# A change to a kernel

A Trainium2 kernel in Tile. Each change is traced through the code before it is run; then its result is given, and at the end why.

## The inputs

The reference program's inputs, by name, type and shape:

~~~text
x: float32 [16, 128, 512]
ctx_1024: float32 [16, 2048, 512]
L0_xattn_wq: float32 [512, 512]
L0_xattn_bq: float32 [512]
L0_xattn_wk: float32 [512, 512]
L0_xattn_bk: float32 [512]
L0_xattn_wv: float32 [512, 512]
L0_xattn_bv: float32 [512]
L0_xattn_wo: float32 [512, 512]
L0_xattn_bo: float32 [512]
L0_attn_in_proj_w: float32 [2048, 512]
L0_attn_conv_w: float32 [1024, 4]
L0_attn_conv_b: float32 [1024]
L0_attn_x_proj_w: float32 [64, 1024]
L0_attn_dt_proj_w: float32 [1024, 32]
L0_attn_dt_proj_b: float32 [1024]
L0_attn_A_log: float32 [1024, 16]
L0_attn_D: float32 [1024]
L0_attn_out_proj_w: float32 [512, 1024]
L0_attn_mlp_w1: float32 [2048, 512]
L0_attn_mlp_b1: float32 [2048]
L0_attn_mlp_w2: float32 [512, 2048]
L0_attn_mlp_b2: float32 [512]
L0_attn_norm1_w: float32 [512]
L0_ffn_cond: float32 [4, 2048, 256]
L0_ffn_mask: float32 [4, 2048]
L0_ffn_W_shared: float32 [512, 512]
L0_ffn_W_expert: float32 [512, 512]
L0_ffn_W_gate: float32 [512, 7]
L0_ffn_bias: float32 [512]
~~~

## The kernel

This version passes the check below. Parts that the changes do not touch are left out, as marked.

~~~python
from contextlib import ExitStack
import concourse.bass as bass
import concourse.tile as tile
from concourse import mybir
from concourse._compat import with_exitstack
from concourse.masks import make_identity
FP = mybir.dt.float32
AF = mybir.ActivationFunctionType
ALU = mybir.AluOpType
AX = mybir.AxisListType
PSUM = bass.MemoryType.PSUM
DRAM = bass.MemoryType.DRAM
P = 128
B, NQ, D, S = 16, 128, 512, 2048
H, HD = 16, 32
KC = D // P
SB = S // 512
DI, DS, DTR = 1024, 16, 32
EC = DI // P
DFF = 2048
FC = DFF // P
GB = 2
GT = GB * NQ
MB = 2
MT = MB * NQ
NE = 7
NH = 4
@with_exitstack
def perceiver_layer(ctx: ExitStack, tc: tile.TileContext, a: dict, out: bass.AP):
    nc = tc.nc
    const = ctx.enter_context(tc.tile_pool(name="const", bufs=1))
    dram = ctx.enter_context(tc.tile_pool(name="dram", bufs=1, space=DRAM))
    ident = const.tile([P, P], FP, tag="ident", name="ident")
    make_identity(nc, ident)
    def const_in(name, shape):
        t = const.tile(shape, FP, tag=name, name=name)
        nc.gpsimd.dma_start(t, a[name])
        return t
    def row_in(pool, name):
        t = pool.tile([P, D], FP, tag=name, name=name)
        nc.gpsimd.dma_start(t, a[name].partition_broadcast(P))
        return t
    x1d = dram.tile([B, NQ, D], FP, tag="x1d", name="x1d")
    zd = dram.tile([B, NQ, D], FP, tag="zd", name="zd")
    bcd = dram.tile([B // GB, 2 * DS, GT], FP, tag="bcd", name="bcd")
    mv = const.tile([P, B, 2], FP, tag="mv", name="mv")
    rstd = const.tile([P, B], FP, tag="rstd", name="rstd")
    mvz = const.tile([P, B, 2], FP, tag="mvz", name="mvz")
    def moments(pool, dst, src):
        st = pool.tile([P, 6], FP, tag="st", name="st", bufs=4)
        nc.vector.bn_stats(st, src)
        nc.vector.bn_aggr(dst, st)
    def mean_square(pool, dst, m):
        n = m.shape[1]
        nc.vector.tensor_tensor(dst, m[:, :, 0], m[:, :, 0], ALU.mult)
        nc.vector.tensor_tensor(dst, dst, m[:, :, 1], ALU.add)
    def inv_sqrt(pool, dst, src, eps):
        n = src.shape[1]
        v, y, t = (pool.tile([P, MB], FP, tag=k, name=k)[:, 0:n] for k in ("rv", "ry", "rt"))
        nc.vector.tensor_scalar_add(v, src, eps)
        nc.scalar.activation(y, v, AF.Ln)
        nc.scalar.activation(y, y, AF.Exp, scale=-0.5)
        nc.vector.tensor_tensor(t, y, y, ALU.mult)
        nc.vector.tensor_tensor(t, t, v, ALU.mult)
        nc.vector.tensor_scalar(t, t, -0.5, 1.5, ALU.mult, ALU.add)
        nc.vector.tensor_tensor(dst, y, t, ALU.mult)
    NG = B // GB
    NU = B * SB * 4
    LAG = 22
    NF = B // MB
    with ExitStack() as es:
        acon = es.enter_context(tc.tile_pool(name="acon", bufs=1))
        keep = es.enter_context(tc.tile_pool(name="keep", bufs=2))
        ssm = es.enter_context(tc.tile_pool(name="ssm", bufs=2))
        psum = es.enter_context(tc.tile_pool(name="psum", bufs=1, space=PSUM))
        att = es.enter_context(ExitStack())
        pool = att.enter_context(tc.tile_pool(name="att", bufs=2))
        es.enter_context(tc.manual_schedule())
        def acon_in(name, shape, src=None):
            t = acon.tile(shape, FP, tag=name, name=name)
            nc.gpsimd.dma_start(t, a[name] if src is None else src)
            return t
        banks = [psum.tile([P, 512], FP, tag=f"s{j}", name=f"bank{j}") for j in range(4)]
        avp = psum.tile([P, 4, P], FP, tag="av", name="avp")
        hst = [psum.tile([P, NH // 2, GT], FP, tag=f"h{i}", name=f"hst{i}") for i in range(2)]
        kvp = psum.tile([P, 512], FP, tag="kv", name="kvp")
        wk = pool.tile([P, KC, 512], FP, tag="wk", name="wk", bufs=1)
        wv = pool.tile([P, KC, 512], FP, tag="wv", name="wv", bufs=1)
# ... lines 89 to 91 left out
        bo = row_in(acon, "bo")
        scale = float(HD) ** -0.5
        nc.vector.tensor_scalar_mul(bq, bq, scale)
        ctx_t, kts, vts, qts, prs, pts, avs, stats, xts, wq_t, wo_t = ({} for _ in range(11))
        def heads(ps):
            return ps.rearrange("p (k q) -> p k q", q=P)
        def load_ctx(g):
            t = pool.tile([P, KC, 512], FP, tag="ctx", name=f"ctx{g}")
            nc.sync.dma_start(t, a["ctxT"][g // SB, g % SB])
            ctx_t[g] = t
        def load_w(i, b):
            t = keep.tile([P, KC, 512], FP, tag="wqo", name=f"wqo{i}_{b}", bufs=1)
            nc.sync.dma_start(t, a["wqkvo"][i])
            return t
        def load_x(b):
            t = keep.tile([P, D], FP, tag="x", name=f"x{b}", bufs=6)
            nc.sync.dma_start(t, a["x"][b])
            xts[b] = t
        def split(u):
            return u // 16, u // 4 % 4, u % 4
        def k_mm(u):
            hg = u % 4
            for kc in range(KC):
                nc.tensor.matmul(
                    kvp,
                    wk[:, kc, hg * P : (hg + 1) * P],
                    ctx_t[u // 4][:, kc, :],
                    start=(kc == 0),
                    stop=(kc == KC - 1),
                )
        def k_out(u):
            hg = u % 4
            t = pool.tile([P, 512], FP, tag="kt", name=f"kt{u}")
            nc.vector.tensor_scalar(t, kvp, bk[:, hg : hg + 1], None, ALU.add)
            kts[u] = t
        def v_mm(u):
            hg = u % 4
            for c in range(4):
                for kc in range(KC):
                    nc.tensor.matmul(
                        kvp[:, c * P : (c + 1) * P],
                        ctx_t[u // 4][:, kc, c * P : (c + 1) * P],
                        wv[:, kc, hg * P : (hg + 1) * P],
                        start=(kc == 0),
                        stop=(kc == KC - 1),
                    )
        def v_out(u):
            t = pool.tile([P, 512], FP, tag="v", name=f"v{u}", bufs=3)
            nc.scalar.copy(t, kvp)
            vts[u] = t
        def scores(u):
            b, sb, hg = split(u)
            for j in range(4):
                rows = slice(j * HD, (j + 1) * HD)
                nc.tensor.matmul(
                    banks[j], qts[b][rows, hg, :], kts[u][rows, :], start=True, stop=True
                )
            del kts[u]
        def maxima(u):
            b, sb, hg = split(u)
            for j in range(4):
                nc.vector.tensor_reduce(
                    stats[b][0][j][:, sb, hg : hg + 1], banks[j], AX.X, ALU.max, negate=True
                )
        def exps(u):
            b, sb, hg = split(u)
            nm, sm = stats[b]
            pr = pool.tile([P, 4, 512], FP, tag="pr", name=f"pr{u}", bufs=1)
# ... lines 160 to 169 left out
        def turn(u, i):
            ps = heads(banks[i])
            for j in range(4):
                nc.tensor.transpose(ps[:, j, :], prs[u][:, j, i * P : (i + 1) * P], ident)
            pT = pool.tile([P, 4, P], FP, tag="pT", name="pT", bufs=4)
            if i % 2 == 0:
                nc.vector.tensor_copy(pT, ps)
            else:
                nc.scalar.copy(pT, ps)
            pts[u, i] = pT
        def weighted(u):
# ... lines 181 to 193 left out
            if hg == 3:
                t = keep.tile([P, 4, P], FP, tag="avs", name=f"avs{b}_{sb}", bufs=5)
                nc.scalar.copy(t, avp)
                avs[b, sb] = t
        def normal(b):
# ... lines 199 to 201 left out
            xn = pool.tile([P, D], FP, tag="xn", name="xn", bufs=1)
# ... lines 203 to 207 left out
            nm = [keep.tile([P, SB, 4], FP, tag=f"nm{j}", name=f"nm{b}_{j}") for j in range(4)]
            sm = keep.tile([P, SB, H], FP, tag="sm", name=f"sm{b}")
            stats[b] = nm, sm
        def turned(b, ps):
            xn = xts.pop((b, "n"))
            for kc in range(KC):
                nc.tensor.transpose(heads(ps)[:, kc, :], xn[:, kc * P : (kc + 1) * P], ident)
            xnT = pool.tile([P, KC, P], FP, tag="xnT", name="xnT", bufs=1)
            nc.vector.tensor_copy(xnT, heads(ps))
            xts[b, "t"] = xnT
        def queries(b, ps):
# ... lines 219 to 229 left out
            qT = pool.tile([P, KC, P], FP, tag="qT", name=f"qT{b}")
# ... lines 231 to 239 left out
        def joined(b):
            parts, sm = stats[b]
            nm = keep.tile([P, SB, H], FP, tag="nm", name=f"nm{b}")
# ... lines 243 to 247 left out
            lo = keep.tile([P, 1, H], FP, tag="lo", name="lo")
# ... lines 249 to 257 left out
        def spread_out(b, sb):
            fx = keep.tile([P, H, HD], FP, tag="fx", name="fx")
            nc.gpsimd.tensor_copy(fx, stats[b][:, sb, :].unsqueeze(2).to_broadcast([P, H, HD]))
            fxs[b, sb] = fx.rearrange("p h d -> p (h d)")
        def scaled(b, sb, ps):
            fx = fxs.pop((b, sb))
            for hg in range(4):
                nc.tensor.transpose(heads(ps)[:, hg, :], fx[:, hg * P : (hg + 1) * P], ident)
            t = avs.pop((b, sb))
            if sb == 0:
                aT = keep.tile([P, KC, P], FP, tag="aT", name="aT", bufs=1)
                avs[b] = aT
                nc.vector.tensor_tensor(aT, t, heads(ps), ALU.mult)
            else:
                nc.vector.tensor_tensor(t, t, heads(ps), ALU.mult)
                nc.gpsimd.tensor_tensor(avs[b], avs[b], t, ALU.add)
        def attended(b, ps):
            aT, wo, x = avs.pop(b), wo_t.pop(b), xts[b]
            for kc in range(KC):
                nc.tensor.matmul(
                    ps, aT[:, kc, :], wo[:, kc, :], start=(kc == 0), stop=(kc == KC - 1)
                )
            nc.vector.tensor_tensor(x, x, ps, ALU.add)
            nc.sync.dma_start(x1d[b], x)
            moments(keep, mv[:, b, :], x)
            inv_sqrt(keep, rstd[:, b : b + 1], mv[:, b, 1:2], 1e-5)
# ... lines 284 to 291 left out
        def bt(t):
            return t.rearrange("p (b t) -> p b t", b=GB)
        def load_win(g, i):
            t = ssm.tile([P, KC, P], FP, tag="ws", name=f"win{g}_{i}", bufs=4)
            nc.sync.dma_start(t, a["win"][i // 4][:, :, (i % 4) * P : (i % 4 + 1) * P])
            wts_in[g, i] = t
        def load_wout(g, i, ec):
            t = ssm.tile([P, KC, P], FP, tag="ws", name=f"wout{g}_{i}_{ec}", bufs=4)
            nc.sync.dma_start(t.rearrange("p a b -> p (a b)"), a["wout"][:, ec, :])
            wts_in[g, i, ec] = t.rearrange("p a b -> p (a b)")
        def normed(b):
            x = xts[b]
            nc.vector.tensor_scalar(
                x, x, mv[:, b, 0:1], rstd[:, b : b + 1], ALU.subtract, ALU.mult
            )
        def z_turned(b, ps):
            g, i = divmod(b, GB)
            if i == 0:
                zTs[g] = ssm.tile([P, KC, GT], FP, tag="zT", name=f"zT{g}", bufs=1)
            for kc in range(KC):
                nc.tensor.transpose(heads(ps)[:, kc, :], xts[b][:, kc * P : (kc + 1) * P], ident)
            nc.scalar.copy(zTs[g][:, :, i * NQ : (i + 1) * NQ], heads(ps))
        def in_proj(g, i, ps):
            w = wts_in.pop((g, i))
            for kc in range(KC):
                nc.tensor.matmul(
                    ps, w[:, kc, :], zTs[g][:, kc, :], start=(kc == 0), stop=(kc == KC - 1)
                )
        def x_part(g, ec, ps):
            ps = ps[:, 0:GT]
            in_proj(g, ec, ps)
            t = ssm.tile([P, GT], FP, tag="xa", name=f"xa{g}_{ec}", bufs=10)
# ... lines 324 to 326 left out
            for k in (2, 1, 0):
                s = 3 - k
                nc.vector.scalar_tensor_tensor(
                    bt(t)[:, :, s:],
                    bt(ps)[:, :, 0 : NQ - s],
                    convw[:, ec, k : k + 1],
                    bt(t)[:, :, s:],
                    ALU.mult,
                    ALU.add,
                )
            xas[g, ec] = t
        def z_part(g, ec, ps):
            ps = ps[:, 0:GT]
            in_proj(g, EC + ec, ps)
            t = ssm.tile([P, GT], FP, tag="zs", name=f"zs{g}_{ec}", bufs=16)
            nc.scalar.copy(t, ps)
            zss[g, ec] = t
        def silus(g, ts):
            for ec in range(EC):
                nc.scalar.activation(ts[g, ec], ts[g, ec], AF.Silu)
            nc.scalar.preload_act_table_set("natural_log_exp_and_others")
        def x_proj(g, ps):
            ps = ps[0 : DTR + 2 * DS, 0:GT]
            for ec in range(EC):
                nc.tensor.matmul(
                    ps, xproj[:, ec, :], xas[g, ec], start=(ec == 0), stop=(ec == EC - 1)
                )
            xd = ssm.tile([DTR + 2 * DS, GT], FP, tag="xd", name=f"xd{g}")
            nc.vector.tensor_copy(xd, ps)
            nc.sync.dma_start(bcd[g], xd[DTR:, :])
            xds[g] = xd
        def load_bc(g, q):
            for base in (0, DS):
                t = ssm.tile([P, NH, GT], FP, tag="bc", name=f"bc{g}_{q}_{base}", bufs=8)
                rows = bcd[g, base + q * NH : base + (q + 1) * NH, :]
                nc.sync.dma_start(
                    t.rearrange("p n t -> p (n t)"),
                    rows.rearrange("n t -> (n t)").partition_broadcast(P),
                )
                bcs[g, q, base > 0] = t
        def dt_first(g, ec, ps):
            ps = ps[:, 0:GT]
            nc.tensor.matmul(
                ps, dtproj[:, ec * P : (ec + 1) * P], xds[g][0:DTR, :], start=True, stop=True
            )
            e = ssm.tile([P, GT], FP, tag="e", name="e", bufs=1)
            nc.scalar.activation(e, ps, AF.Abs, bias=dtb[:, ec : ec + 1])
            nc.scalar.activation(e, e, AF.Exp, scale=-1.0)
            dt = ssm.tile([P, GT], FP, tag="dt", name="dt")
            nc.vector.tensor_scalar(dt, ps, dtb[:, ec : ec + 1], 0.0, ALU.add, ALU.max)
            u = ssm.tile([P, GT], FP, tag="u", name="u", bufs=1)
            nc.gpsimd.tensor_scalar(u, e, 1.0, 1.0, ALU.mult, ALU.add)
            dts[g, ec] = dt, e, u
        def dt_second(g, ec):
            dt, e, u = dts[g, ec]
            nc.vector.scalar_tensor_tensor(e, u, 1.0, e, ALU.subtract, ALU.subtract)
            nc.scalar.activation(u, u, AF.Ln)
            nc.gpsimd.tensor_tensor(dt, dt, e, ALU.subtract)
            nc.gpsimd.tensor_tensor(dt, dt, u, ALU.add)
            dx = ssm.tile([P, GT], FP, tag="dx", name="dx")
            nc.gpsimd.tensor_tensor(dx, dt, xas[g, ec], ALU.mult)
            dts[g, ec] = dt, dx
        def inputs(g, r):
# ... lines 390 to 392 left out
            for i in range(2):
                w = ssm.tile([P, NH // 2, GT], FP, tag="w", name=f"w{i}", bufs=6)
# ... lines 395 to 401 left out
        def anew(i):
            nc.vector.memset(hst[i].rearrange("p n (b t) -> p (n b) t", b=GB)[:, :, 0:1], 0.0)
        def decays(g, r, i):
# ... lines 405 to 414 left out
            if q == 0 and i == 1:
                y = ssm.tile([P, GT], FP, tag="y", name="y")
                nc.scalar.activation(y, xas[g, ec], AF.Copy, scale=dskip[:, ec : ec + 1])
                ys[g, ec] = y
        def scan(g, r, i):
# ... lines 420 to 431 left out
            elif (q, i) == (0, 1):
                s = ssm.tile([P, 2, GT], FP, tag="ysum", name="ysum", bufs=1)
# ... lines 434 to 438 left out
            if (q, i) == (3, 1):
# ... lines 440 to 442 left out
                nc.gpsimd.tensor_tensor(y, y, s[:, 1, :], ALU.add)
                nc.gpsimd.tensor_tensor(zss[g, ec], y, zss[g, ec], ALU.mult)
                del ysum[g, ec], xas[g, ec], dts[g, ec]
        def projected(g, i, ps):
            b = g * GB + i
            x = xts.pop(b)
            for ec in range(EC):
                nc.tensor.matmul(
                    ps,
                    zss[g, ec][:, i * NQ : (i + 1) * NQ],
                    wts_in.pop((g, i, ec)),
                    start=(ec == 0),
                    stop=(ec == EC - 1),
                )
                if ec + 4 < EC:
                    load_wout(g, i, ec + 4)
            nc.vector.tensor_tensor(x, x, ps, ALU.add)
            moments(keep, mvz[:, b, :], x)
            if b // MB == NF - 1:
                xrs[b] = x
            else:
                nc.sync.dma_start(zd[b], x)
            done.add(b)
        fpool, fcs, xrs, hss, mTs, fTs, accs, stage, done = [], {}, {}, {}, {}, {}, {}, {}, set()
        wfs, turn_of = {}, [0]
        def open_ffn():
            p = es.enter_context(tc.tile_pool(name="ffn", bufs=1))
            fpool.append(p)
            def put_in(name, src, shape):
                t = p.tile(shape, FP, tag=name, name=name)
                nc.gpsimd.dma_start(t, src)
                fcs[name] = t
            put_in("normw", a["normw"].partition_broadcast(P), [P, D])
            put_in("b1", a["b1"], [P, FC])
            put_in("b2", a["b2"].partition_broadcast(P), [P, D])
            put_in("wg", a["wg"], [P, KC, NE])
            put_in("fbias", a["fbias"].partition_broadcast(P), [P, D])
            put_in("wsh", a["wsh"], [P, KC, D])
        def load_wex():
            fcs["wex"] = keep.tile([P, KC, D], FP, tag="wqo", name="wex", bufs=1)
            nc.sync.dma_start(fcs["wex"], a["wex"])
        def bank():
            t = (banks[0], banks[1], avp.rearrange("p k q -> p (k q)"), kvp)[turn_of[0] % 4]
            turn_of[0] += 1
            return t
        def seqs(m):
            return [(i, m * MB + i) for i in range(MB)]
        def load_wf(m, k, q):
            for i in range(2):
                t = fpool[0].tile([P, 1024], FP, tag="wf", name=f"wf{m}_{k}_{q}_{i}", bufs=4)
                if k == 1:
                    t = t.rearrange("p (a b) -> p a b", b=256)
                    nc.sync.dma_start(t, a["w1"][q][:, :, i * 256 : (i + 1) * 256])
                else:
                    t = t.rearrange("p (a b) -> p a b", b=512)
                    nc.sync.dma_start(t, a["w2"][:, q * 4 + i * 2 : q * 4 + i * 2 + 2, :])
                wfs[m, k, q, i] = t
        def load_z(m):
            for i, b in seqs(m):
                assert b in done
                xrs[b] = fpool[0].tile([P, D], FP, tag="xr", name=f"xr{b}", bufs=4)
                nc.sync.dma_start(xrs[b], zd[b])
        def load_x1(m):
            for i, b in seqs(m):
                t = keep.tile([P, H, HD], FP, tag="fx", name=f"x1_{b}")
                stage[b, "x1"] = t.rearrange("p h d -> p (h d)")
                nc.sync.dma_start(stage[b, "x1"], x1d[b])
        def small(name, shape):
            return fpool[0].tile(shape, FP, tag=name, name=name, bufs=2)
        def z_norm(m):
            ms, r = small("ms", [P, MB]), small("rz", [P, MB])
            mean_square(keep, ms, mvz[:, m * MB : (m + 1) * MB, :])
            inv_sqrt(keep, r, ms, 1e-6)
            for i, b in seqs(m):
                nc.vector.scalar_tensor_tensor(
                    xrs[b], xrs[b], r[:, i : i + 1], fcs["normw"], ALU.mult, ALU.mult
                )
        def turned_in(src, b, key):
            ps = bank()
            for kc in range(KC):
                nc.tensor.transpose(heads(ps)[:, kc, :], src[:, kc * P : (kc + 1) * P], ident)
            stage[b, key] = ps
        def turned_out(m, key, dst):
            t = fpool[0].tile([P, KC, MT], FP, tag=key, name=f"{key}{m}")
            dst[m] = t
            for i, b in seqs(m):
                copy = nc.vector.tensor_copy if i else nc.scalar.copy
                copy(t[:, :, i * NQ : (i + 1) * NQ], heads(stage.pop((b, key))))
        def hidden(m, q):
            if q == 0:
                turn_of[0] += 2
            ps = [bank(), bank()]
            for j in range(4):
                w = wfs[m, 1, q, j // 2]
                for kc in range(KC):
                    nc.tensor.matmul(
                        ps[j // 2][:, j % 2 * MT : (j % 2 + 1) * MT],
                        w[:, kc, j % 2 * P : (j % 2 + 1) * P],
                        mTs[m][:, kc, :],
                        start=(kc == 0),
                        stop=(kc == KC - 1),
                    )
            stage[m, q] = ps
        def gelus(m, q):
            ps = stage.pop((m, q))
            t = fpool[0].tile([P, 4, MT], FP, tag="hs", name=f"hs{m}_{q}", bufs=4)
            for j in range(4):
                fc = q * 4 + j
                nc.scalar.activation(
                    t[:, j, :],
                    ps[j // 2][:, j % 2 * MT : (j % 2 + 1) * MT],
                    AF.Gelu,
                    bias=fcs["b1"][:, fc : fc + 1],
                )
            nc.scalar.preload_act_table_set("natural_log_exp_and_others")
            hss[m, q] = t
        def second(m, q):
            if q == 0:
                accs[m] = [bank(), bank()]
            for j in range(4):
                for i in range(MB):
                    nc.tensor.matmul(
                        accs[m][i],
                        hss[m, q][:, j, i * NQ : (i + 1) * NQ],
                        wfs[m, 2, q, j // 2][:, j % 2, :],
                        start=(q == 0 and j == 0),
                        stop=(q == 3 and j == 3),
                    )
        def with_b2(m):
            for i, b in seqs(m):
                nc.gpsimd.tensor_tensor(xrs[b], xrs[b], fcs["b2"], ALU.add)
        def mlp_sum(m):
            mv2 = small("mv2", [P, MB, 2])
            for i, b in seqs(m):
                nc.vector.tensor_tensor(xrs[b], xrs[b], accs[m][i], ALU.add)
                moments(keep, mv2[:, i, :], xrs[b])
            r, ms = small("r2", [P, MB]), small("ms", [P, MB])
            mean_square(keep, ms, mv2)
            inv_sqrt(keep, r, ms, 1e-6)
            stage[m, "r2"] = r
        def mlp_norm(m):
            mv3, r, r3 = small("mv3", [P, MB, 2]), stage.pop((m, "r2")), small("r3", [P, MB])
            for i, b in seqs(m):
                nc.vector.scalar_tensor_tensor(
                    xrs[b], xrs[b], r[:, i : i + 1], fcs["normw"], ALU.mult, ALU.mult
                )
                nc.vector.tensor_tensor(xrs[b], xrs[b], stage.pop((b, "x1")), ALU.add)
                moments(keep, mv3[:, i, :], xrs[b])
            inv_sqrt(keep, r3, mv3[:, :, 1], 1e-5)
            stage[m, "r3"] = mv3, r3
        def flat_tile(name):
            return keep.tile([P, 4, P], FP, tag="avs", name=name, bufs=5).rearrange(
                "p a b -> p (a b)"
            )
        def last_norm(m):
            mv3, r3 = stage.pop((m, "r3"))
            for i, b in seqs(m):
                xf = flat_tile(f"xf{b}")
                nc.vector.tensor_scalar(
                    xf, xrs[b], mv3[:, i, 0:1], r3[:, i : i + 1], ALU.subtract, ALU.mult
                )
                nc.gpsimd.tensor_tensor(xrs[b], xrs[b], fcs["fbias"], ALU.add)
                stage[b, "xf"] = xf
        def gate(m):
            ps = bank()[:, 0 : MB * 8].rearrange("p (i e) -> p i e", e=8)[:, :, 0:NE]
            for i in range(MB):
                for kc in range(KC):
                    nc.tensor.matmul(
                        ps[:, i, :],
                        fTs[m][:, kc, i * NQ : (i + 1) * NQ],
                        fcs["wg"][:, kc, :],
                        start=(kc == 0),
                        stop=(kc == KC - 1),
                    )
            stage[m, "g"] = ps
        def gated(m):
            pg = stage.pop((m, "g"))
            gm, gs = small("gm", [P, MB, 1]), small("gs", [P, MB, 1])
            sc, top = small("sc", [P, MB, 8]), small("top", [P, MB, 8])
            nc.vector.tensor_reduce(gm, pg, AX.X, ALU.max)
            nc.vector.memset(sc, 0.0)
            nc.vector.tensor_tensor(
                sc[:, :, 0:NE], pg, gm.to_broadcast([P, MB, NE]), ALU.subtract
            )
            nc.scalar.activation(sc[:, :, 0:NE], sc[:, :, 0:NE], AF.Exp)
            nc.vector.tensor_reduce(gs, sc[:, :, 0:NE], AX.X, ALU.add)
            nc.vector.reciprocal(gs, gs)
            nc.vector.tensor_tensor(
                sc[:, :, 0:NE], sc[:, :, 0:NE], gs.to_broadcast([P, MB, NE]), ALU.mult
            )
            for i in range(MB):
                nc.vector.max(top[:, i, :], sc[:, i, :])
            nc.vector.tensor_tensor(gs, top[:, :, 0:1], top[:, :, 1:2], ALU.add)
            nc.vector.reciprocal(gs, gs)
            nc.vector.tensor_tensor(
                top[:, :, 0:2], top[:, :, 0:2], gs.to_broadcast([P, MB, 2]), ALU.mult
            )
            nc.vector.tensor_tensor(gs, top[:, :, 0:1], top[:, :, 1:2], ALU.add)
            stage[m, "gs"] = gs
        def experts(m, i):
            b = m * MB + i
            ps = [bank(), bank()]
            for t, w in zip(ps, (fcs["wex"], fcs["wsh"])):
                for kc in range(KC):
                    nc.tensor.matmul(
                        t,
                        fTs[m][:, kc, i * NQ : (i + 1) * NQ],
                        w[:, kc, :],
                        start=(kc == 0),
                        stop=(kc == KC - 1),
                    )
            stage[b, "e"] = ps
        def result(m, i):
            b = m * MB + i
            pe, psh = stage.pop((b, "e"))
            r = flat_tile(f"res{b}")
            nc.vector.scalar_tensor_tensor(
                r, pe, stage[m, "gs"][:, i, :], xrs[b], ALU.mult, ALU.add
            )
            nc.vector.tensor_tensor(r, r, psh, ALU.add)
            nc.sync.dma_start(out[b], r)
        units = []
        def unit(loads=(), pe=(), post=()):
            units.append(([*loads], [*pe], [*post]))
        def call(f, *xs):
            return lambda: f(*xs)
        def turn_unit(m, loads):
            unit(
                loads,
                [call(z_norm, m)] + [lambda i=i, b=b: turned_in(xrs[b], b, "mT") for i, b in seqs(m)],
                [call(turned_out, m, "mT", mTs)],
            )
        def hidden_units(m, also):
            for q in range(4):
                unit([call(load_wf, m, 1, q)], [call(hidden, m, q)], [call(gelus, m, q)])
                if also:
                    units[-1][2].extend(
                        [[call(mlp_norm, m - 1)], [call(last_norm, m - 1)], [], []][q]
                    )
            if also:
                units[-1][1].extend(turn_f(m - 1))
                units[-1][2].append(call(turned_out, m - 1, "fT", fTs))
        def turn_f(m):
            return [
                lambda i=i, b=b: turned_in(stage.pop((b, "xf")), b, "fT") for i, b in seqs(m)
            ]
        def expert_units(m):
            for i in range(MB):
                unit((), [call(experts, m, i)], [call(result, m, i)])
            units[-2][1].insert(0, call(gate, m))
            units[-2][2].insert(0, call(gated, m))
        def second_units(m):
            for q in range(4):
                unit([call(load_wf, m, 2, q)], [call(second, m, q)])
            units[-4][0].append(call(load_x1, m))
            units[-2][2].append(call(with_b2, m))
            units[-1][2].append(call(mlp_sum, m))
        def feed(k):
            if k + 1 < len(units):
                for f in units[k + 1][0]:
                    f()
            if k:
                for f in units[k - 1][2]:
                    f()
            if k < len(units):
                for f in units[k][1]:
                    f()
        unit((), [call(load_z, 0)])
        turn_unit(0, ())
        for m in range(NF - 1):
            hidden_units(m, m > 0)
            if m:
                expert_units(m - 1)
            second_units(m)
            if m < NF - 2:
                units[-4][0].append(call(load_z, m + 1))
                units[-3][2].append(call(z_norm, m + 1))
                units[-2][1].extend(
                    lambda i=i, b=b: turned_in(xrs[b], b, "mT") for i, b in seqs(m + 1)
                )
                units[-2][2].append(call(turned_out, m + 1, "mT", mTs))
        feeds = len(units)
        m = NF - 1
        units[-1][2].extend([call(mlp_norm, m - 1), call(last_norm, m - 1)])
        unit((), turn_f(m - 1), [call(turned_out, m - 1, "fT", fTs)])
        expert_units(m - 1)
        turn_unit(m, ())
        hidden_units(m, False)
        second_units(m)
        units[-1][2].extend([call(mlp_norm, m), call(last_norm, m)])
        unit()
        unit((), turn_f(m), [call(turned_out, m, "fT", fTs)])
        unit()
        expert_units(m)
        early, late, loads = ({} for _ in range(3))
        def put(where, u, f):
            where.setdefault(u, []).append(f)
        for b in range(B):
            s = 16 * b
            if b:
                put(loads, s - 8, lambda b=b: load_x(b))
                put(loads, s - 8, lambda b=b: wq_t.update({b: load_w(0, b)}))
                put(early, s - 6, lambda b=b: normal(b))
                put(late, s - 5, lambda ps, b=b: turned(b, ps))
                put(late, s - 4, lambda ps, b=b: queries(b, ps))
            e = s + 16
            put(loads, e - 2, lambda b=b: wo_t.update({b: load_w(3, b)}))
            put(early, e + 1, lambda b=b: joined(b))
            for sb in range(SB):
                put(early, e + 1 + sb, lambda b=b, sb=sb: spread_out(b, sb))
                put(late, e + 2 + sb, lambda ps, b=b, sb=sb: scaled(b, sb, ps))
            put(late, e + 6, lambda ps, b=b: attended(b, ps))
            put(early, e + 7, lambda b=b: normed(b))
            put(late, e + 8, lambda ps, b=b: z_turned(b, ps))
        for g in range(NG):
            p = 32 * (g + 1)
            for ec in range(EC):
                put(loads, p + 8 + ec, lambda g=g, ec=ec: load_win(g, ec))
                put(loads, p + 8 + ec, lambda g=g, ec=ec: load_win(g, EC + ec))
                put(late, p + 9 + ec, lambda ps, g=g, ec=ec: x_part(g, ec, ps))
                put(late, p + 9 + ec, lambda ps, g=g, ec=ec: z_part(g, ec, ps))
            put(early, p + 17, lambda g=g: silus(g, xas))
            put(late, p + 18, lambda ps, g=g: x_proj(g, ps))
            for q in range(4):
                put(loads, p + 19 + q, lambda g=g, q=q: load_bc(g, q))
            put(early, p + 19, lambda g=g: silus(g, zss))
            s = p + LAG
            for ec in range(EC):
                put(late, s - 3 + 4 * ec, lambda ps, g=g, ec=ec: dt_first(g, ec, ps))
                put(early, s - 2 + 4 * ec, lambda g=g, ec=ec: dt_second(g, ec))
            for i in range(GB):
                for ec in range(4):
                    put(loads, s + 32 + 2 * i, lambda g=g, i=i, ec=ec: load_wout(g, i, ec))
                put(late, s + 33 + 2 * i, lambda ps, g=g, i=i: projected(g, i, ps))
        load_x(0)
        nc.sync.dma_start(wk, a["wqkvo"][1])
        load_ctx(0)
        nc.sync.dma_start(wv, a["wqkvo"][2])
        wo = load_w(3, -1)
        nc.scalar.preload_act_table_set("natural_log_exp_and_others")
        nc.scalar.activation(aneg, aneg, AF.Exp)
        nc.vector.tensor_scalar_mul(aneg, aneg, -1.0)
        bvx = keep.tile([P, KC, P], FP, tag="fx", name="bvx")
        nc.vector.tensor_copy(bvx, bv.unsqueeze(2).to_broadcast([P, KC, P]))
        k_mm(0)
        k_out(0)
        v_mm(0)
        v_out(0)
        ps = banks[0]
        for kc in range(KC):
            nc.tensor.matmul(ps, bvx[:, kc, :], wo[:, kc, :], start=(kc == 0), stop=(kc == KC - 1))
        nc.vector.tensor_tensor(bo, bo, ps, ALU.add)
        wq_t[0] = load_w(0, 0)
        load_ctx(1)
# ... lines 797 to 803 left out
        for u in range(last):
            live = u < NU
            g, r = divmod(u - 32 - LAG, 32)
            scans = 0 <= g < NG
            for f in loads.get(u, ()):
                f()
            if u % 4 == 3 and u // 4 + 2 < B * SB:
                load_ctx(u // 4 + 2)
            if scans:
                decays(g, r, 0)
            if u > NU:
                while fed < feeds * (u - NU) // (last - 1 - NU):
                    feed(fed)
                    fed += 1
            if live:
                scores(u)
            if 1 <= u <= NU:
                weighted(u - 1)
            if u == NU:
                att.close()
                open_ffn()
            if u == NU + 8:
                load_wex()
            if live:
                maxima(u)
            if u + 1 < NU:
                k_mm(u + 1)
            for f in early.get(u, ()):
                f()
            if live:
                exps(u)
            if scans:
                scan(g, r, 0)
            if u + 1 < NU:
                k_out(u + 1)
            if live:
                for i in range(4):
                    turn(u, i)
            if scans:
                decays(g, r, 1)
            for i, f in enumerate(late.get(u, ())):
                f(banks[i % 4 if live else 2 + i % 2])
            if u + 1 < NU:
                v_mm(u + 1)
            if scans:
# ... lines 849 to 860 left out
    def rows(m):
        return m.reshape(-1, P, m.shape[1]).transpose(1, 0, 2)
    def chan(v):
        return v.reshape(-1, P).T
    def quarters(m):
        return np.stack([rows(m[:, i * 512 : (i + 1) * 512]) for i in range(4)])
# ... lines 867 to 897 left out
def kernel(**inputs):
# ... lines 899 to 904 left out
    for name, arr in laid.items():
        arrays[f"in_{name}_dram"] = arr
        args[name] = nc.dram_tensor(
            f"in_{name}_dram", arr.shape, mybir.dt.from_np(arr.dtype), kind="ExternalInput"
        ).ap()
    out = nc.dram_tensor("out_0_dram", (B, NQ, D), FP, kind="ExternalOutput").ap()
# ... lines 911 to 915 left out
~~~

## The check

Each version is built for the chip and then run in the instruction-level simulator with its race detector on. The run must end, and the outputs must be finite and agree with the reference within bounds. A version can fail by a data race, a semaphore race, a deadlock, NaN or inf, wrong values, a read of memory that it has not written, or a refusal by the build. The simulator fills memory that was never written with NaN and refuses most reads of bytes that still belong to an earlier tile. Tile gives a tile its slot at its first write; tiles of one tag take their slots in the order in which the code first writes them, while other ready work may be reordered; a deadlock over slots is found when the kernel is built. The race detector takes semaphore waits and drains, with what follows from them, as order. Queue order serves between TensorE's matmuls and transposes, except in the row-tile case below; on another engine it does not order a compute instruction's write after an earlier compute instruction's read, whatever the distance. It also counts as data races, when nothing orders them, two engines on one PSUM bank and 32-partition quadrant, reads included; two matmuls from different row tiles of one tiling mode into one bank and quadrant; and two Pool instructions in which different Q7 cores both read or both write the same 16 partitions, the cores being counted from each operand's start partition. A wait on an engine's compute instruction covers its earlier compute instructions. Most reads of SBUF or PSUM bytes last written under another tensor's name are refused, padding included.

## Change 1, to the kernel above

~~~diff
--- before.py
+++ after.py
@@ -351,7 +351,7 @@
                 nc.tensor.matmul(
                     ps, xproj[:, ec, :], xas[g, ec], start=(ec == 0), stop=(ec == EC - 1)
                 )
-            xd = ssm.tile([DTR + 2 * DS, GT], FP, tag="xd", name=f"xd{g}")
+            xd = ssm.tile([DTR + 2 * DS, GT], FP, tag="xd", name=f"xd{g}", bufs=1)
             nc.vector.tensor_copy(xd, ps)
             nc.sync.dma_start(bcd[g], xd[DTR:, :])
             xds[g] = xd
@@ -470,14 +470,19 @@
             fpool.append(p)
             def put_in(name, src, shape):
                 t = p.tile(shape, FP, tag=name, name=name)
-                nc.gpsimd.dma_start(t, src)
+                nc.sync.dma_start(t, src)
                 fcs[name] = t
-            put_in("normw", a["normw"].partition_broadcast(P), [P, D])
+            turned_pair(0)
+            load_wf(0, 1, 0)
             put_in("b1", a["b1"], [P, FC])
-            put_in("b2", a["b2"].partition_broadcast(P), [P, D])
-            put_in("wg", a["wg"], [P, KC, NE])
-            put_in("fbias", a["fbias"].partition_broadcast(P), [P, D])
-            put_in("wsh", a["wsh"], [P, KC, D])
+            load_wf(0, 1, 1)
+        def load_rows():
+            for name in ("b2", "fbias"):
+                fcs[name] = fpool[0].tile([P, D], FP, tag=name, name=name)
+                nc.sync.dma_start(fcs[name], a[name].partition_broadcast(P))
+            for name, n in (("wg", NE), ("wsh", D)):
+                fcs[name] = fpool[0].tile([P, KC, n], FP, tag=name, name=name)
+                nc.sync.dma_start(fcs[name], a[name])
         def load_wex():
             fcs["wex"] = keep.tile([P, KC, D], FP, tag="wqo", name="wex", bufs=1)
             nc.sync.dma_start(fcs["wex"], a["wex"])
@@ -497,18 +502,23 @@
                     t = t.rearrange("p (a b) -> p a b", b=512)
                     nc.sync.dma_start(t, a["w2"][:, q * 4 + i * 2 : q * 4 + i * 2 + 2, :])
                 wfs[m, k, q, i] = t
+        def load_normw():
+            fcs["normw"] = acon.tile([P, D], FP, tag="bo", name="normw")
+            nc.sync.dma_start(fcs["normw"], a["normw"].partition_broadcast(P))
         def load_z(m):
             for i, b in seqs(m):
                 assert b in done
-                xrs[b] = fpool[0].tile([P, D], FP, tag="xr", name=f"xr{b}", bufs=4)
+                if m:
+                    xrs[b] = fpool[0].tile([P, D], FP, tag="xr", name=f"xr{b}", bufs=4)
+                else:
+                    xrs[b] = keep.tile([P, D], FP, tag="x", name=f"xr{b}", bufs=6)
                 nc.sync.dma_start(xrs[b], zd[b])
         def load_x1(m):
             for i, b in seqs(m):
-                t = keep.tile([P, H, HD], FP, tag="fx", name=f"x1_{b}")
-                stage[b, "x1"] = t.rearrange("p h d -> p (h d)")
+                stage[b, "x1"] = fpool[0].tile([P, D], FP, tag="x1", name=f"x1_{b}", bufs=2)
                 nc.sync.dma_start(stage[b, "x1"], x1d[b])
         def small(name, shape):
-            return fpool[0].tile(shape, FP, tag=name, name=name, bufs=2)
+            return keep.tile(shape, FP, tag=name, name=name, bufs=2)
         def z_norm(m):
             ms, r = small("ms", [P, MB]), small("rz", [P, MB])
             mean_square(keep, ms, mvz[:, m * MB : (m + 1) * MB, :])
@@ -517,17 +527,25 @@
                 nc.vector.scalar_tensor_tensor(
                     xrs[b], xrs[b], r[:, i : i + 1], fcs["normw"], ALU.mult, ALU.mult
                 )
-        def turned_in(src, b, key):
-            ps = bank()
+        def turned_in(src, b, key, ps=None):
+            ps = bank() if ps is None else ps
             for kc in range(KC):
                 nc.tensor.transpose(heads(ps)[:, kc, :], src[:, kc * P : (kc + 1) * P], ident)
             stage[b, key] = ps
-        def turned_out(m, key, dst):
-            t = fpool[0].tile([P, KC, MT], FP, tag=key, name=f"{key}{m}")
-            dst[m] = t
+        def x_turned(m, ii):
+            for i in ii:
+                b = m * MB + i
+                turned_in(stage.pop((b, "xf")), b, "fT")
+            for i in ii:
+                b = m * MB + i
+                fTs[b] = fpool[0].tile([P, KC, NQ], FP, tag=f"fT{i}", name=f"fT{b}")
+                nc.vector.tensor_copy(fTs[b], heads(stage.pop((b, "fT"))))
+        def turned_pair(m):
+            t = fpool[0].tile([P, KC, MT], FP, tag="mT", name=f"mT{m}")
+            mTs[m] = t
             for i, b in seqs(m):
                 copy = nc.vector.tensor_copy if i else nc.scalar.copy
-                copy(t[:, :, i * NQ : (i + 1) * NQ], heads(stage.pop((b, key))))
+                copy(t[:, :, i * NQ : (i + 1) * NQ], heads(stage.pop((b, "mT"))))
         def hidden(m, q):
             if q == 0:
                 turn_of[0] += 2
@@ -559,86 +577,95 @@
         def second(m, q):
             if q == 0:
                 accs[m] = [bank(), bank()]
-            for j in range(4):
-                for i in range(MB):
-                    nc.tensor.matmul(
-                        accs[m][i],
-                        hss[m, q][:, j, i * NQ : (i + 1) * NQ],
-                        wfs[m, 2, q, j // 2][:, j % 2, :],
-                        start=(q == 0 and j == 0),
-                        stop=(q == 3 and j == 3),
-                    )
+            order = [(j, i) for j in range(4) for i in range(MB)]
+            if q == 3:
+                order.sort(key=lambda ji: ji[1])
+            for j, i in order:
+                nc.tensor.matmul(
+                    accs[m][i],
+                    hss[m, q][:, j, i * NQ : (i + 1) * NQ],
+                    wfs[m, 2, q, j // 2][:, j % 2, :],
+                    start=(q == 0 and j == 0),
+                    stop=(q == 3 and j == 3),
+                )
         def with_b2(m):
             for i, b in seqs(m):
                 nc.gpsimd.tensor_tensor(xrs[b], xrs[b], fcs["b2"], ALU.add)
-        def mlp_sum(m):
-            mv2 = small("mv2", [P, MB, 2])
-            for i, b in seqs(m):
-                nc.vector.tensor_tensor(xrs[b], xrs[b], accs[m][i], ALU.add)
-                moments(keep, mv2[:, i, :], xrs[b])
-            r, ms = small("r2", [P, MB]), small("ms", [P, MB])
+        def mlp_sum(m, ii):
+            n = len(ii)
+            mv2, r, ms = small("mv2", [P, n, 2]), small("r2", [P, n]), small("ms", [P, n])
+            for j, i in enumerate(ii):
+                x = xrs[m * MB + i]
+                nc.vector.tensor_tensor(x, x, accs[m][i], ALU.add)
+                moments(keep, mv2[:, j, :], x)
             mean_square(keep, ms, mv2)
             inv_sqrt(keep, r, ms, 1e-6)
-            stage[m, "r2"] = r
-        def mlp_norm(m):
-            mv3, r, r3 = small("mv3", [P, MB, 2]), stage.pop((m, "r2")), small("r3", [P, MB])
-            for i, b in seqs(m):
+            stage[m, *ii, "r2"] = r
+        def mlp_norm(m, ii):
+            n, r = len(ii), stage.pop((m, *ii, "r2"))
+            mv3, r3 = small("mv3", [P, n, 2]), small("r3", [P, n])
+            for j, i in enumerate(ii):
+                b = m * MB + i
+                x = xrs[b]
                 nc.vector.scalar_tensor_tensor(
-                    xrs[b], xrs[b], r[:, i : i + 1], fcs["normw"], ALU.mult, ALU.mult
-                )
-                nc.vector.tensor_tensor(xrs[b], xrs[b], stage.pop((b, "x1")), ALU.add)
-                moments(keep, mv3[:, i, :], xrs[b])
+                    x, x, r[:, j : j + 1], fcs["normw"], ALU.mult, ALU.mult
+                )
+                nc.vector.tensor_tensor(x, x, stage.pop((b, "x1")), ALU.add)
+                moments(keep, mv3[:, j, :], x)
             inv_sqrt(keep, r3, mv3[:, :, 1], 1e-5)
-            stage[m, "r3"] = mv3, r3
+            stage[m, *ii, "r3"] = mv3, r3
         def flat_tile(name):
             return keep.tile([P, 4, P], FP, tag="avs", name=name, bufs=5).rearrange(
                 "p a b -> p (a b)"
             )
-        def last_norm(m):
-            mv3, r3 = stage.pop((m, "r3"))
-            for i, b in seqs(m):
+        def last_norm(m, ii):
+            mv3, r3 = stage.pop((m, *ii, "r3"))
+            for j, i in enumerate(ii):
+                b = m * MB + i
                 xf = flat_tile(f"xf{b}")
                 nc.vector.tensor_scalar(
-                    xf, xrs[b], mv3[:, i, 0:1], r3[:, i : i + 1], ALU.subtract, ALU.mult
+                    xf, xrs[b], mv3[:, j, 0:1], r3[:, j : j + 1], ALU.subtract, ALU.mult
                 )
                 nc.gpsimd.tensor_tensor(xrs[b], xrs[b], fcs["fbias"], ALU.add)
                 stage[b, "xf"] = xf
-        def gate(m):
-            ps = bank()[:, 0 : MB * 8].rearrange("p (i e) -> p i e", e=8)[:, :, 0:NE]
-            for i in range(MB):
+        def gate(m, ii):
+            n = len(ii)
+            ps = bank()[:, 0 : n * 8].rearrange("p (i e) -> p i e", e=8)[:, :, 0:NE]
+            for j, i in enumerate(ii):
                 for kc in range(KC):
                     nc.tensor.matmul(
-                        ps[:, i, :],
-                        fTs[m][:, kc, i * NQ : (i + 1) * NQ],
+                        ps[:, j, :],
+                        fTs[m * MB + i][:, kc, :],
                         fcs["wg"][:, kc, :],
                         start=(kc == 0),
                         stop=(kc == KC - 1),
                     )
-            stage[m, "g"] = ps
-        def gated(m):
-            pg = stage.pop((m, "g"))
-            gm, gs = small("gm", [P, MB, 1]), small("gs", [P, MB, 1])
-            sc, top = small("sc", [P, MB, 8]), small("top", [P, MB, 8])
+            stage[m, *ii, "g"] = ps
+        def gated(m, ii):
+            n, pg = len(ii), stage.pop((m, *ii, "g"))
+            gm, gs = small("gm", [P, n, 1]), small("gs", [P, n, 1])
+            sc, top = small("sc", [P, n, 8]), small("top", [P, n, 8])
             nc.vector.tensor_reduce(gm, pg, AX.X, ALU.max)
             nc.vector.memset(sc, 0.0)
             nc.vector.tensor_tensor(
-                sc[:, :, 0:NE], pg, gm.to_broadcast([P, MB, NE]), ALU.subtract
+                sc[:, :, 0:NE], pg, gm.to_broadcast([P, n, NE]), ALU.subtract
             )
             nc.scalar.activation(sc[:, :, 0:NE], sc[:, :, 0:NE], AF.Exp)
             nc.vector.tensor_reduce(gs, sc[:, :, 0:NE], AX.X, ALU.add)
             nc.vector.reciprocal(gs, gs)
             nc.vector.tensor_tensor(
-                sc[:, :, 0:NE], sc[:, :, 0:NE], gs.to_broadcast([P, MB, NE]), ALU.mult
-            )
-            for i in range(MB):
-                nc.vector.max(top[:, i, :], sc[:, i, :])
+                sc[:, :, 0:NE], sc[:, :, 0:NE], gs.to_broadcast([P, n, NE]), ALU.mult
+            )
+            for j in range(n):
+                nc.vector.max(top[:, j, :], sc[:, j, :])
             nc.vector.tensor_tensor(gs, top[:, :, 0:1], top[:, :, 1:2], ALU.add)
             nc.vector.reciprocal(gs, gs)
             nc.vector.tensor_tensor(
-                top[:, :, 0:2], top[:, :, 0:2], gs.to_broadcast([P, MB, 2]), ALU.mult
+                top[:, :, 0:2], top[:, :, 0:2], gs.to_broadcast([P, n, 2]), ALU.mult
             )
             nc.vector.tensor_tensor(gs, top[:, :, 0:1], top[:, :, 1:2], ALU.add)
-            stage[m, "gs"] = gs
+            for j, i in enumerate(ii):
+                stage[m * MB + i, "gs"] = gs[:, j, :]
         def experts(m, i):
             b = m * MB + i
             ps = [bank(), bank()]
@@ -646,7 +673,7 @@
                 for kc in range(KC):
                     nc.tensor.matmul(
                         t,
-                        fTs[m][:, kc, i * NQ : (i + 1) * NQ],
+                        fTs[b][:, kc, :],
                         w[:, kc, :],
                         start=(kc == 0),
                         stop=(kc == KC - 1),
@@ -657,7 +684,7 @@
             pe, psh = stage.pop((b, "e"))
             r = flat_tile(f"res{b}")
             nc.vector.scalar_tensor_tensor(
-                r, pe, stage[m, "gs"][:, i, :], xrs[b], ALU.mult, ALU.add
+                r, pe, stage.pop((b, "gs")), xrs[b], ALU.mult, ALU.add
             )
             nc.vector.tensor_tensor(r, r, psh, ALU.add)
             nc.sync.dma_start(out[b], r)
@@ -670,33 +697,28 @@
             unit(
                 loads,
                 [call(z_norm, m)] + [lambda i=i, b=b: turned_in(xrs[b], b, "mT") for i, b in seqs(m)],
-                [call(turned_out, m, "mT", mTs)],
-            )
-        def hidden_units(m, also):
+                [call(turned_pair, m)],
+            )
+        both = tuple(range(MB))
+        def hidden_units(m):
             for q in range(4):
                 unit([call(load_wf, m, 1, q)], [call(hidden, m, q)], [call(gelus, m, q)])
-                if also:
-                    units[-1][2].extend(
-                        [[call(mlp_norm, m - 1)], [call(last_norm, m - 1)], [], []][q]
-                    )
-            if also:
-                units[-1][1].extend(turn_f(m - 1))
-                units[-1][2].append(call(turned_out, m - 1, "fT", fTs))
-        def turn_f(m):
-            return [
-                lambda i=i, b=b: turned_in(stage.pop((b, "xf")), b, "fT") for i, b in seqs(m)
-            ]
+            if m:
+                units[-4][2].append(call(mlp_norm, m - 1, both))
+                units[-3][2].append(call(last_norm, m - 1, both))
+                units[-1][1].insert(0, call(x_turned, m - 1, both))
         def expert_units(m):
             for i in range(MB):
                 unit((), [call(experts, m, i)], [call(result, m, i)])
-            units[-2][1].insert(0, call(gate, m))
-            units[-2][2].insert(0, call(gated, m))
+            units[-2][1].insert(0, call(gate, m, both))
+            units[-2][2].insert(0, call(gated, m, both))
         def second_units(m):
             for q in range(4):
                 unit([call(load_wf, m, 2, q)], [call(second, m, q)])
             units[-4][0].append(call(load_x1, m))
             units[-2][2].append(call(with_b2, m))
-            units[-1][2].append(call(mlp_sum, m))
+            if m < NF - 1:
+                units[-1][2].append(call(mlp_sum, m, both))
         def feed(k):
             if k + 1 < len(units):
                 for f in units[k + 1][0]:
@@ -707,10 +729,8 @@
             if k < len(units):
                 for f in units[k][1]:
                     f()
-        unit((), [call(load_z, 0)])
-        turn_unit(0, ())
         for m in range(NF - 1):
-            hidden_units(m, m > 0)
+            hidden_units(m)
             if m:
                 expert_units(m - 1)
             second_units(m)
@@ -720,20 +740,22 @@
                 units[-2][1].extend(
                     lambda i=i, b=b: turned_in(xrs[b], b, "mT") for i, b in seqs(m + 1)
                 )
-                units[-2][2].append(call(turned_out, m + 1, "mT", mTs))
-        feeds = len(units)
+                units[-2][2].append(call(turned_pair, m + 1))
+        units[0][0].clear()
+        units[1][0].clear()
+        feeds = len(units) - 1
         m = NF - 1
-        units[-1][2].extend([call(mlp_norm, m - 1), call(last_norm, m - 1)])
-        unit((), turn_f(m - 1), [call(turned_out, m - 1, "fT", fTs)])
+        units[-1][1].append(call(z_norm, m))
+        turn_unit(m, ())
+        units[-1][1].pop(0)
+        hidden_units(m)
         expert_units(m - 1)
-        turn_unit(m, ())
-        hidden_units(m, False)
         second_units(m)
-        units[-1][2].extend([call(mlp_norm, m), call(last_norm, m)])
-        unit()
-        unit((), turn_f(m), [call(turned_out, m, "fT", fTs)])
-        unit()
-        expert_units(m)
+        for i in both:
+            units[-1][1].extend(call(f, m, (i,)) for f in (mlp_sum, mlp_norm, last_norm))
+        for i in both:
+            units[-1][1].extend([call(x_turned, m, (i,)), call(gate, m, (i,))])
+            units[-1][1].extend([call(experts, m, i), call(gated, m, (i,)), call(result, m, i)])
         early, late, loads = ({} for _ in range(3))
         def put(where, u, f):
             where.setdefault(u, []).append(f)
@@ -774,6 +796,11 @@
                 for ec in range(4):
                     put(loads, s + 32 + 2 * i, lambda g=g, i=i, ec=ec: load_wout(g, i, ec))
                 put(late, s + 33 + 2 * i, lambda ps, g=g, i=i: projected(g, i, ps))
+        put(loads, NU - 20, load_normw)
+        put(loads, NU - 5, lambda: load_z(0))
+        put(early, NU - 3, lambda: z_norm(0))
+        for i, b in seqs(0):
+            put(late, NU - 1, lambda ps, b=b: turned_in(xrs[b], b, "mT", ps))
         load_x(0)
         nc.sync.dma_start(wk, a["wqkvo"][1])
         load_ctx(0)
@@ -815,6 +842,8 @@
                 while fed < feeds * (u - NU) // (last - 1 - NU):
                     feed(fed)
                     fed += 1
+            if u == NU + 1:
+                load_rows()
             if live:
                 scores(u)
             if 1 <= u <= NU:
~~~

### Trace

1. Hunks in order.
 - `xd`: `bufs=1` in `ssm`.
 - `open_ffn`: DMAs move to sync; it now runs `turned_pair(0)`, `load_wf(0, 1, 0)`, `b1`, `load_wf(0, 1, 1)`. `load_rows` takes `b2`, `fbias`, `wg`, `wsh`.
 - `load_normw`: `normw` goes into `acon` tag `bo`.
 - `load_z(0)`: `keep` tag `x` (6 slots). `x1` gets a tag in `fpool` (2 slots). `small` moves to `keep`.
 - `turned_in` takes an optional bank; `x_turned` writes `fT0`/`fT1`; `turned_pair` writes `mT`.
 - `second`: matmul order at q=3. `mlp_sum`, `mlp_norm`, `last_norm`, `gate`, `gated` take an index tuple `ii`.
 - `experts`/`result`: `fTs[b]`, `stage.pop((b, "gs"))`.
 - Unit list: first two units gone, `feeds = len(units) - 1`, tail rebuilt.
 - Schedule: `load_normw` at 236, `load_z(0)` at 251, `z_norm(0)` at 253, the m=0 transposes at 255; `load_rows` at 257.

2. `xd` with one slot. With p = 32(g+1), `x_proj` writes it at p+18. The last reader is `dt_first` with ec=7, at s-3+28 = p+47. The next `xd` is written at p+50. The `bcd[g]` store also reads it and is traced at p+18. Every reader is traced before the next writer, so one slot serves.

3. Does `normw` overwrite a live `bo`? The printed uses of `bo` are its load and the start-up add. Its per-sequence reader is in left-out lines; `attended` prints its accumulation without it. The last `normal` is at 240-6 = 234 and the last `queries` is late at 236. The load is at 236, and the slot waits for `bo`'s readers. `z_norm(0)` at 253 is the first user of `normw`. Nothing printed puts a reader after that, though `joined(15)` at 257 is partly left out, so a small uncertainty remains.

4. Tag `x` at u=251. `projected(g, i)` is the last use of x(2g+i), at 32g+87+2i: x10 at 247, x11 at 249, x12 at 279, x13 at 281, x14 and x15 at 311 and 313 and then kept. Live at 251 are x12 to x15, which is four, plus `xr0` and `xr1`, which makes six. No `x` tile is allocated afterwards. `assert b in done` for b=0,1 holds since 87 and 89.

5. Which banks hold the early transposes? At 255, `late` may hold `dt_first` (224+19+12 = 255, g=6, ec=3), put first, then the two transposes. The values mod 16 of the b-loop entries (11, 12, 2 to 6, 8) do not include 15. So `dt_first` takes banks[0], b0 takes banks[1], b1 takes banks[2]. Each `turn(255, i)` evacuates its bank earlier in the same trip. At 256, `live` is false, so `scores` and `turn` do not run. `decays` is partly left out, but the h-state has its own PSUM tiles. `turned_pair(0)` reads banks[1] and banks[2] before `late.get(256)`, which is empty. Both sources are intact.

6. Does the new `mT0` overwrite att data in use? `weighted(255)` and `att.close()` precede `open_ffn`. `turned_pair` uses `fpool[0]`, appended just before the call. Old att readers are all traced by then, so the waits on their releases can be met.

7. First feeds. Units 0 to 3 are `hidden(0, q)`, 4 to 7 `second(0, q)`. The cleared loads of units 0 and 1 are exactly the two `load_wf` groups issued by `open_ffn`, filling the four `wf` slots. `feed(1)` loads q=2 after `hidden(0, 0)` was traced in `feed(0)`. `b1` is issued before `gelus(0, 0)`. `feed` cannot run before u=257, and `load_rows` at 257 precedes `with_b2(0)` (post of unit 6), `last_norm(0)` (post of unit 9) and `gate` (unit 12). `load_wex` at 264 follows `attended(15)` at 262, the last reader of `wqo`, and with 67 feeds over about 57 trips unit 12 comes near u=268. Each source is written before its first read.

8. Bank rotation. `turn_of` starts at 0. Hidden 0 takes counts 2,3 (avp, kvp), q1 4,5, q2 6,7, q3 8,9; `accs[0]` takes 10,11 (avp, kvp); the m=1 transposes take 12,13 (banks 0, 1), evacuated by `turned_pair(1)` before `second(0, 3)`. Hidden(1, q0) takes 16,17; q2 ends at 21; `x_turned(0)` takes 22,23 (avp, kvp, whose q1 data `gelus` read) and copies out at once. Hidden q3 takes 24,25, the banks of q2, but `gelus(1, 2)` is a post run before that PE part. Gate takes 26, experts 27,28 and 29,30, `accs[1]` 31,32. The experts(0) pair 27,28 was read by `result(0, 0)` in the feed of the second expert unit. The next transposes take 33,34, off the accumulators. A middle trip repeats this shifted. Late work at u>=256 keeps to banks 2 and 3. No bank is rewritten before its reader is traced.

9. Unit tail. Unit 67 is `second(6, 3)` plus `z_norm(7)`; the loop feeds 0 to 66, so `z_norm(7)` comes after the loop, hence after `projected` at 311 and 313 has set `xrs[14]` and `xrs[15]`. `turn_unit(7)` drops its own `z_norm` by `pop(0)`, so the scaling happens once. `mlp_sum(6)` is a post of 67, `mlp_norm(6)` of 69, `last_norm(6)` of 70, `x_turned(6)` in the PE part of 72. `with_b2(7)` runs in `feed(78)` before its PE part, so `b2` is in before the sum.

10. Last unit. `order.sort` by i is stable, so for q=3 accumulator 0 gets j=0..3, then accumulator 1; start stays at q=0, j=0, stop at j=3, in different banks. Then `mlp_sum` reads both accumulators before `experts(7, 0)`, at next counts +2 and +3, wraps onto their banks. Gate 0 is read by `gated` before gate 1 reuses its bank, and `result(7, 0)` precedes `experts(7, 1)`. `fT0` and `fT1` of m=6 are finished by units 73 and 74.

11. `load_z(m+1)` is traced before `result(m-1, 1)`: can sync block? For m=2, xr6 and xr7 take the slots of xr2 and xr3, so sync waits for Vector's `result(1, 1)`. That result needs experts' matmuls, `gs`, and an `avs` slot whose releasing store is earlier on sync. None needs a DMA queued behind the load. For its slots, `load_x1(m)` just ahead waits only for `mlp_norm(m-1)`, traced earlier. No cycle closes. `load_z(6)` is called in `feed(53)`, near u=302, after `done` has 12 and 13 (281).

12. Space in bytes per partition. `small` adds eight tags of 32 and two of 64, doubled: 768 in `keep`; `xd` frees 1024. The att phase falls by 256. The new ffn pool is b1 64, b2 2048, wg 128, fbias 2048, wsh 8192, wf 16384, xr 8192, x1 4096, mT 4096, fT 4096, hs 16384 = 65728. The printed att tiles sum to 8192+8192+16384+4096+6144+8192+8192+2048+2048+4096 = 67584. The ffn pool fits where att was.

13. Shapes and engines. With n=1, `pg` is [P,1,7], `sc[:, j, :]` is [P,8] for `max`, `gs[:, j, :]` is [P,1], and `mv3[:, :, 1]` is [P,n] for `inv_sqrt`. `memset(sc, 0.0)` covers column 7. `gated` and `result` give each Vector instruction at most one PSUM tensor input, since the Trainium skill (PSUM) says a second reads as zeros. GpSimd touches only SBUF here. `gs` keeps one tile per call in two slots, and both results precede the second next `gated`.

14. Weighing. No certain fault was found. The riskiest new access is the early m=0 path: `xr0` in tag `x` and its transpose held in banks[1]/[2] until `turned_pair(0)`; it closes on `projected` at 249 and on `turned_pair(0)` standing in `open_ffn` at 256, before any later bank write. The residue is the unseen last reader of `bo`. The forecast is a pass.

Verdict before the run: it passes the check (chance of passing: 82 in 100).

### Result

The version passed the check. It also gave the right result on a Trainium2 chip.

## Why change 1 passed

A near version deadlocked:

~~~text
DeadlockException: Deadlock detected!
Tile fx_28237 (needed by I-28238, InstTensorCopy from kernel.py::260) is waiting for a slot of tag 'fx' (without tag= or offset=, a tile's tag is its name) of pool 'keep' (bufs=2); all of that tag's slots are held by x1_0_28207, x1_1_28209.
Tile wf0_2_3_0_28322 (needed by I-28323, InstDMACopy from kernel.py::503) is waiting for a slot of tag 'wf' of pool 'ffn' (bufs=4); all of that tag's slots are held by wf0_2_1_0_28267, wf0_2_1_1_28269, wf0_2_2_0_28310, wf0_2_2_1_28312.
If the tiles on a line above must be live at the same time, raise bufs= for their tag or give some of them another tag.
  line 941, in kernel: with tile.TileContext(nc) as tc:
~~~

From that version to this one:

~~~diff
--- before.py
+++ after.py
@@ -516,6 +516,5 @@
         def load_x1(m):
             for i, b in seqs(m):
-                t = keep.tile([P, H, HD], FP, tag="fx", name=f"x1_{b}")
-                stage[b, "x1"] = t.rearrange("p h d -> p (h d)")
+                stage[b, "x1"] = fpool[0].tile([P, D], FP, tag="x1", name=f"x1_{b}", bufs=2)
                 nc.sync.dma_start(stage[b, "x1"], x1d[b])
         def small(name, shape):
~~~

The easiest place to break is `load_x1`. With the two lead-in units gone, `second(0, 0)` is unit 4, so `feed(3)` calls `load_x1(0)`. With 67 feeds over about 57 trips (`last` is in left-out lines), `feed(3)` runs at u=260. In that trip feeds precede `early`, which holds `spread_out(15, 3)` at e+1+sb = 260.

In the near version x1 used `keep` tag "fx", two slots. The message shows `x1_0` and `x1_1` holding both, with a later `fx` from an `InstTensorCopy` waiting. They stay held until `mlp_norm(0)`, after `second(0, 3)` and `mlp_sum(0)`. The slots follow first-write order, so the `fx` of `spread_out` cannot pass. Likely `scaled(15, 3)`'s transposes then hold up the later matmuls on TensorE, so `wf0_2_1` and `wf0_2_2` keep their slots and `wf0_2_3_0` waits too.

`fpool[0].tile([P, D], FP, tag="x1", ..., bufs=2)` gives x1 its own slots; each later pair waits only for `mlp_norm(m-1)`, traced earlier. The kernel before the change shared "fx" safely: its two extra units put `load_x1(0)` in `feed(5)`, near u=261, after the last `spread_out`. The deciding rule, slots by tag in first-write order, comes from the check's text and the message.

The trace in hindsight. The forecast was right. Step 11 came nearest: `load_x1(m)` "waits only for `mlp_norm(m-1)`" is true with the new tag, but it tests later trips only. Step 12 counts x1 as 4096 bytes. Neither asks why x1 left "fx", nor sets `feed(3)` beside `spread_out(15, 3)` at 260, so the likeliest failure was missed and step 14 names the m=0 path as riskiest.

Steps 3, 7 and 9 lean on left-out lines: the last reader of `bo`, the about 57 trips, and the feeds after the loop. The pass finds no fault from the `bo` slot reuse and settles the cycle doubt of step 11; the exact `last` stays unseen.

To carry over. When a change drops leading units from an interleaved schedule, recompute the trip at which each prefetch first writes its tile, and compare it with the last allocation by the earlier phase of any tag they share, including how long the prefetched tile stays live.
